# A change to a kernel

A Trainium2 kernel in Tile for eight cores. Each change is traced through the code before it is run; then its result is given, and at the end why.

## The reference

~~~python
import numpy as np
import jax
import jax.numpy as jnp
def _softmax(x, axis=-1):
    return jax.nn.softmax(x, axis=axis)
def _gelu(x):
    return jax.nn.gelu(x, approximate=True)
def _silu(x):
    return jax.nn.silu(x)
def _sigmoid(x):
    return jax.nn.sigmoid(x)
def _layernorm(x, axis=-1, eps=1e-05):
    m = jnp.mean(x, axis=axis, keepdims=True)
    v = jnp.var(x, axis=axis, keepdims=True)
    return (x - m) / jnp.sqrt(v + eps)
def _scatter_add(tgt, idx, src, axis=0):
    return tgt.at[idx].add(src)
def _segment_sum(src, seg, n):
    return jax.ops.segment_sum(src, seg, n)
kernel_name = 'mk_prb_d1_jaxref_r8_41c45a'
def setup_float32(seed: int=0):
    np.random.seed(seed)
    _w = jnp.asarray
    def _L0_attn_setup():
        import jax, jax.numpy as jnp
        import numpy as np
        D_MODEL = 128
        NUM_HEADS = 16
        HEAD_DIM = D_MODEL // NUM_HEADS
        BATCH = 64
        SEQ = 64
        def _rope(x):
            B, S, D = x.shape
            half = D // 2
            inv_freq = 1.0 / 10000.0 ** (jnp.arange(half, dtype=jnp.float32) / half)
            ang = jnp.arange(S, dtype=jnp.float32)[:, None] * inv_freq[None, :]
            cos, sin = (jnp.cos(ang), jnp.sin(ang))
            xe, xo = (x[..., 0::2], x[..., 1::2])
            out_e = xe * cos - xo * sin
            out_o = xe * sin + xo * cos
            return jnp.stack([out_e, out_o], axis=-1).reshape(B, S, D)
        key = jax.random.key(0)
        ks = jax.random.split(key, 9)
        s = 1.0 / np.sqrt(D_MODEL)
        return {'x': jax.random.normal(ks[0], (BATCH, SEQ, D_MODEL), dtype=jnp.float32), 'Wq': jax.random.normal(ks[1], (D_MODEL, D_MODEL), dtype=jnp.float32) * s, 'bq': jax.random.normal(ks[2], (D_MODEL,), dtype=jnp.float32) * s, 'Wk': jax.random.normal(ks[3], (D_MODEL, D_MODEL), dtype=jnp.float32) * s, 'bk': jax.random.normal(ks[4], (D_MODEL,), dtype=jnp.float32) * s, 'Wv': jax.random.normal(ks[5], (D_MODEL, D_MODEL), dtype=jnp.float32) * s, 'bv': jax.random.normal(ks[6], (D_MODEL,), dtype=jnp.float32) * s, 'Wo': jax.random.normal(ks[7], (D_MODEL, D_MODEL), dtype=jnp.float32) * s, 'bo': jax.random.normal(ks[8], (D_MODEL,), dtype=jnp.float32) * s}
    _L0_attn_in = _L0_attn_setup()
    def _L0_ffn_setup():
        import jax, jax.numpy as jnp
        import numpy as np
        FP8_MAX = 448.0
        def quant_fp8(x):
            amax = jnp.max(jnp.abs(x)).astype(jnp.float32)
            scale = jnp.minimum(FP8_MAX / jnp.maximum(amax, 1e-12), FP8_MAX)
            x_fp8 = jnp.clip(x * scale, -FP8_MAX, FP8_MAX).astype(jnp.float8_e4m3fn)
            return (x_fp8, 1.0 / scale)
        key = jax.random.key(0)
        k1, k2, k3 = jax.random.split(key, 3)
        B, S, IN, OUT = (4, 1024, 128, 128)
        input = jax.random.normal(k1, (B, S, IN), dtype=jnp.float32)
        bound = 1.0 / np.sqrt(IN)
        weight = jax.random.uniform(k2, (OUT, IN), dtype=jnp.float32, minval=-bound, maxval=bound)
        bias = jax.random.uniform(k3, (OUT,), dtype=jnp.float32, minval=-bound, maxval=bound)
        return {'input': input, 'weight': weight, 'bias': bias}
    _L0_ffn_in = _L0_ffn_setup()
    _d = {'L0_attn_x': _L0_attn_in['x'], 'L0_attn_Wq': _L0_attn_in['Wq'], 'L0_attn_bq': _L0_attn_in['bq'], 'L0_attn_Wk': _L0_attn_in['Wk'], 'L0_attn_bk': _L0_attn_in['bk'], 'L0_attn_Wv': _L0_attn_in['Wv'], 'L0_attn_bv': _L0_attn_in['bv'], 'L0_attn_Wo': _L0_attn_in['Wo'], 'L0_attn_bo': _L0_attn_in['bo'], 'L0_ffn_weight': _L0_ffn_in['weight'], 'L0_ffn_bias': _L0_ffn_in['bias']}
    _x0 = _d['L0_attn_x']
    _d['L0_attn_x'] = jax.random.normal(jax.random.fold_in(jax.random.key(0), 1), (32, 256, 128), dtype=_x0.dtype)
    del _x0
    return _d
def reference_float32(L0_attn_x, L0_attn_Wq, L0_attn_bq, L0_attn_Wk, L0_attn_bk, L0_attn_Wv, L0_attn_bv, L0_attn_Wo, L0_attn_bo, L0_ffn_weight, L0_ffn_bias):
    def _L0_attn_ref(x, Wq, bq, Wk, bk, Wv, bv, Wo, bo):
        import jax, jax.numpy as jnp
        import numpy as np
        D_MODEL = 128
        NUM_HEADS = 16
        HEAD_DIM = D_MODEL // NUM_HEADS
        BATCH = 64
        SEQ = 64
        def _rope(x):
            B, S, D = x.shape
            half = D // 2
            inv_freq = 1.0 / 10000.0 ** (jnp.arange(half, dtype=jnp.float32) / half)
            ang = jnp.arange(S, dtype=jnp.float32)[:, None] * inv_freq[None, :]
            cos, sin = (jnp.cos(ang), jnp.sin(ang))
            xe, xo = (x[..., 0::2], x[..., 1::2])
            out_e = xe * cos - xo * sin
            out_o = xe * sin + xo * cos
            return jnp.stack([out_e, out_o], axis=-1).reshape(B, S, D)
        B, S, D = x.shape
        q = _rope(x @ Wq.T + bq)
        k = _rope(x @ Wk.T + bk)
        v = x @ Wv.T + bv
        q = q.reshape(B, S, NUM_HEADS, HEAD_DIM).transpose(0, 2, 1, 3)
        k = k.reshape(B, S, NUM_HEADS, HEAD_DIM).transpose(0, 2, 1, 3)
        v = v.reshape(B, S, NUM_HEADS, HEAD_DIM).transpose(0, 2, 1, 3)
        scale = 1.0 / np.sqrt(HEAD_DIM)
        scores = jnp.einsum('bhqd,bhkd->bhqk', q, k) * scale
        attn = jax.nn.softmax(scores, axis=-1)
        vals = jnp.einsum('bhqk,bhkd->bhqd', attn, v)
        vals = vals.transpose(0, 2, 1, 3).reshape(B, S, D)
        return vals @ Wo.T + bo
    def _L0_ffn_ref(input, weight, bias):
        import jax, jax.numpy as jnp
        import numpy as np
        FP8_MAX = 448.0
        def quant_fp8(x):
            amax = jnp.max(jnp.abs(x)).astype(jnp.float32)
            scale = jnp.minimum(FP8_MAX / jnp.maximum(amax, 1e-12), FP8_MAX)
            x_fp8 = jnp.clip(x * scale, -FP8_MAX, FP8_MAX).astype(jnp.float8_e4m3fn)
            return (x_fp8, 1.0 / scale)
        prev_shape = input.shape
        x2d = input.reshape(-1, weight.shape[1])
        w_fp8, w_scale = quant_fp8(weight)
        x_fp8, x_scale = quant_fp8(x2d)
        acc = jnp.matmul(x_fp8.astype(jnp.float32), w_fp8.astype(jnp.float32).T)
        out2d = (acc * (x_scale * w_scale) + bias).astype(jnp.bfloat16)
        out = out2d.reshape(*prev_shape[:-1], weight.shape[0]).astype(input.dtype)
        return out
    x = L0_attn_x
    xn = _layernorm(x, axis=-1)
    x = x + _L0_attn_ref(xn, L0_attn_Wq, L0_attn_bq, L0_attn_Wk, L0_attn_bk, L0_attn_Wv, L0_attn_bv, L0_attn_Wo, L0_attn_bo) + _L0_ffn_ref(xn, L0_ffn_weight, L0_ffn_bias)
    return x
_drawn_inputs = setup_float32
def setup_float32(seed=0):
    import zlib
    import numpy as np
    out = dict(_drawn_inputs(seed))
    spreads = {}
    factors = {'L0_attn_bq': 6.245, 'L0_attn_bk': 8.0}
    for name, (base, spread) in spreads.items():
        noise = np.random.default_rng([zlib.crc32(name.encode()), seed]).standard_normal(out[name].shape)
        drawn = base * np.exp(spread * noise) if base else spread * noise
        out[name] = jnp.asarray(drawn.astype(out[name].dtype))
    for name, factor in factors.items():
        out[name] = (out[name] * factor).astype(out[name].dtype)
    return out
def setup_inputs():
    return {k: jnp.asarray(v).astype(jnp.bfloat16) for k, v in setup_float32(0).items()}
def reference(**inputs):
    out = reference_float32(**{k: v.astype(jnp.float32) for k, v in inputs.items()})
    return jax.tree.map(lambda v: v.astype(jnp.bfloat16), out)
~~~

## The kernel

This version passes the check below.

~~~python
import numpy as np
import concourse.bass as bass
import concourse.tile as tile
from concourse import mybir
from concourse.libnrt import (
    PhysicalAddress,
    get_dma_mask_from_physical,
    logical_to_physical_core_id,
)
DT = mybir.dt
AF = mybir.ActivationFunctionType
ALU = mybir.AluOpType
AX = mybir.AxisListType
ENG = mybir.EngineType
BF = DT.bfloat16
F32 = DT.float32
NB = 4
H = 16
VW = 10
SAFE = 1e18
EXP_SCALE = float(1.0 / np.sqrt(8.0))
VELT = float(2**20)
SUBN = float(1.5 * 2**14)
FMAX = 448.0
HOT = {2: 2, 4: 2, 5: 2, 6: 1, 9: 1, 10: 3, 11: 2, 12: 1, 13: 1, 14: 2, 15: 2, 16: 1, 17: 2, 18: 1, 19: 1, 20: 2, 21: 2}
def input_shard_spec():
    return {"L0_attn_x": (("core_a", "core_b", "hbm"), None, None)}
def _tables():
    import ml_dtypes
    d = np.arange(128)
    inv = 1.0 / 10000.0 ** ((d // 2).astype(np.float64) / 64.0)
    col = np.arange(256)
    pos = 2 * (col % 128) + col // 128
    ang = pos[None, :] * inv[:, None]
    sign = np.where(d % 2 == 0, -1.0, 1.0)[:, None]
    rope = np.stack([np.cos(ang), np.sin(ang) * sign], axis=1)
    ident = np.eye(128)
    perm = ident[:, d ^ 1]
    eye = np.concatenate([ident, perm], axis=1)
    mask = np.stack([((d % 32) // 8 == j) for j in range(4)], axis=1)
    bf = ml_dtypes.bfloat16
    return rope.astype(bf), eye.astype(bf), mask.astype(bf)
def kernel(tc, ins, outs):
    nc = tc.nc
    x = ins["L0_attn_x"]
    out = outs[0]
    rope_np, eye_np, mask_np = _tables()
    rope_d = nc.inline_tensor(np.concatenate([rope_np.reshape(128, 512), mask_np], axis=1), name="ropetab")
    eye_d = nc.inline_tensor(eye_np, name="eyetab")
    from contextlib import ExitStack
    with ExitStack() as es:
        cp = es.enter_context(tc.tile_pool(name="const", bufs=1))
        wk = es.enter_context(tc.tile_pool(name="work", bufs=2))
        pb = es.enter_context(tc.tile_pool(name="probs", bufs=6))
        ps_s = es.enter_context(tc.tile_pool(name="ps_s", bufs=2, space=bass.MemoryType.PSUM))
        ps_o = es.enter_context(tc.tile_pool(name="ps_o", bufs=1, space=bass.MemoryType.PSUM))
        ps_w = es.enter_context(tc.tile_pool(name="ps_w", bufs=1, space=bass.MemoryType.PSUM))
        every = cp.tile([1, 8], F32, name="every")
        flags = cp.tile([1, 8], F32, name="flags")
        recvx = cp.tile([128, 8, 1024], BF, name="recvx")
        recv = [cp.tile([128, 8, 256], BF, name=f"recv{b}") for b in range(NB)]
        with tc.collective(
            replica_groups=[list(range(8))],
            shared_outs=[every[:], flags[:], recvx[:]] + [r[:] for r in recv],
            sems=3 + NB,
        ) as cc:
            fallback = _body(tc, nc, ins, x, out, rope_d, eye_d, cp, wk, pb, ps_s, ps_o, ps_w, every, flags, recvx, recv, cc)
        fallback()
def _body(tc, nc, ins, x, out, rope_d, eye_d, cp, wk, pb, ps_s, ps_o, ps_w, every, flags, recvx, recv, cc):
    xt = cp.tile([128, NB, 2, 128], BF, name="xt")
    xv = x[:, :, :].rearrange("b (p i) d -> b p (i d)", i=2)
    eye = cp.tile([128, 256], BF, name="eye")
    ropem = cp.tile([128, 516], BF, name="ropem")
    wq = cp.tile([128, 128], BF, name="wq")
    wkk = cp.tile([128, 128], BF, name="wkk")
    wv = cp.tile([128, 128], BF, name="wv")
    wo = cp.tile([128, 128], BF, name="wo")
    wf = cp.tile([128, 128], BF, name="wf")
    bl = cp.tile([128, 4, 128], BF, name="bl")
    rb = cp.tile([128, 128], BF, name="rb")
    bvc = cp.tile([128, 1], BF, name="bvc")
    ones = cp.tile([128, 256], BF, name="ones")
    onef = cp.tile([1, 128], F32, name="onef")
    eps = cp.tile([128, 1], F32, name="eps")
    wT = cp.tile([128, 4, 128], BF, name="wT")
    wT2 = cp.tile([128, 2, 128], BF, name="wT2")
    st6 = cp.tile([128, NB * 2, 6], F32, name="st6")
    mv = cp.tile([128, NB * 2, 2], F32, name="mv")
    lnv = cp.tile([128, NB * 2], F32, name="lnv")
    rstd = cp.tile([128, NB * 2], F32, name="rstd")
    xn = cp.tile([128, NB * 2, 128], BF, name="xn")
    xT = cp.tile([128, NB, 256], BF, name="xT")
    qk = cp.tile([128, NB, 2, 256], BF, name="qk")
    qm = cp.tile([128, NB, 4, 256], BF, name="qm")
    vp = [cp.tile([128, 2, 544], BF, name=f"vp{b}") for b in range(NB)]
    onez = cp.tile([128, 160], BF, name="onez")
    amx = cp.tile([128, 2], F32, name="amx")
    ams = cp.tile([1, 2], F32, name="ams")
    scl = cp.tile([128, 8], F32, name="scl")
    wfq = cp.tile([128, 128], BF, name="wfq")
    wfT = cp.tile([128, 128], BF, name="wfT")
    wfb = cp.tile([128, 128], BF, name="wfb")
    fsc = cp.tile([128, 1], F32, name="fsc")
    xqT = cp.tile([128, NB, 256], BF, name="xqT")
    xb = cp.tile([128, NB, 2, 128], F32, name="xb")
    rz = cp.tile([128, NB, 256], F32, name="rz")
    lz = cp.tile([128, 256], F32, name="lz")
    zero = cp.tile([128, 1], F32, name="zero")
    outt = [cp.tile([128, 2, 128], BF, name=f"outt{b}") for b in range(NB)]
    warm = cp.tile([128, 256], BF, name="warm")
    row = cp.tile([1, 2], F32, name="row")
    bvb = cp.tile([128, 128], BF, name="bvb")
    bb = cp.tile([128, 1, 128], F32, name="bb")
    chk = cp.tile([128, NB], F32, name="chk")
    chkf = cp.tile([1, 1], F32, name="chkf")
    fl = cp.tile([1, 8], F32, name="fl")
    fls = cp.tile([1, 1], F32, name="fls")
    ok = cp.tile([1, 1], DT.int32, name="ok")
    onec = cp.tile([128, 1], F32, name="onec")
    def swap_bias():
        for m in range(2):
            sw = bl[0:1, 2:4, :].rearrange("p q (a two) -> p q a two", two=2)
            st = bl[0:1, 0:2, :].rearrange("p q (a two) -> p q a two", two=2)
            nc.gpsimd.tensor_copy(sw[:, :, :, m], st[:, :, :, 1 - m])
    nc.vector.memset(bl[:].rearrange("p a c -> p (a c)").bitcast(F32), 0.0)
    nc.sync.dma_start(out=xt[:, 0, :, :].rearrange("p i d -> p (i d)"), in_=xv[0])
    nc.sync.dma_start(out=eye[:], in_=eye_d[:, :])
    nc.sync.dma_start(out=wq[:], in_=ins["L0_attn_Wq"][:, :])
    nc.sync.dma_start(out=wkk[:], in_=ins["L0_attn_Wk"][:, :])
    nc.sync.dma_start(out=xt[:, 1, :, :].rearrange("p i d -> p (i d)"), in_=xv[1])
    nc.sync.dma_start(out=ropem[:], in_=rope_d[:, :])
    nc.sync.dma_start(out=wv[:], in_=ins["L0_attn_Wv"][:, :])
    nc.sync.dma_start(out=wo[:], in_=ins["L0_attn_Wo"][:, :])
    nc.sync.dma_start(out=xt[:, 2:NB, :, :].rearrange("p b i d -> p b (i d)"), in_=xv[2:NB].rearrange("b p c -> p b c"))
    nc.sync.dma_start(out=wf[:], in_=ins["L0_ffn_weight"][:, :])
    nc.vector.memset(warm[:], 1.0)
    nc.vector.memset(onec[:], 1.0)
    nc.vector.memset(eps[:], 1e-5)
    nc.vector.memset(onef[:], 1.0)
    nc.vector.memset(zero[:], 0.0)
    for b in range(2, NB):
        nc.gpsimd.memset(vp[b][:].rearrange("p k c -> p (k c)").bitcast(F32), 0.0)
    nc.gpsimd.dma_start(out=bl[0:1, 0, :], in_=ins["L0_attn_bq"][:].rearrange("(a d) -> a d", a=1))
    nc.gpsimd.dma_start(out=bl[0:1, 1, :], in_=ins["L0_attn_bk"][:].rearrange("(a d) -> a d", a=1))
    nc.gpsimd.memset(ones[:], 1.0)
    swap_bias()
    nc.gpsimd.memset(onez[:], 0.0)
    nc.gpsimd.memset(onez[:].rearrange("p (j c) -> p j c", c=40)[:, :, 0:8], 1.0)
    nc.gpsimd.memset(rb[:], 0.0)
    nc.gpsimd.dma_start(out=rb[0:1, :], in_=ins["L0_attn_bo"][:].rearrange("(a d) -> a d", a=1))
    nc.gpsimd.dma_start(out=rb[1:2, :], in_=ins["L0_ffn_bias"][:].rearrange("(a d) -> a d", a=1))
    nc.gpsimd.dma_start(out=bvc[:], in_=ins["L0_attn_bv"][:].rearrange("(p a) -> p a", a=1))
    ident = eye[:, 0:128]
    perm = eye[:, 128:256]
    cosb = ropem[:, 0:256].unsqueeze(1).broadcast_to([128, 2, 256])
    sinb = ropem[:, 256:512].unsqueeze(1).broadcast_to([128, 2, 256])
    mask = ropem[:, 512:516]
    nc.gpsimd.tensor_copy(bvb[:], bvc[:].broadcast_to([128, 128]))
    nc.gpsimd.memset(fl[:], 0.0)
    xt2 = xt[:].rearrange("p b i d -> p (b i d)")
    def arms():
        for arm in tc.SwitchCoreId([ENG.Pool, ENG.SP], n=256):
            rank = arm.logical % 8
            node = arm.node_id_4 & 1
            dst = logical_to_physical_core_id(arm.logical - rank, node, trn_type="TRN2")
            inc = 0
            for r in range(1, 8):
                src = logical_to_physical_core_id(arm.logical - rank + r, node, trn_type="TRN2")
                inc += bin(get_dma_mask_from_physical(src, dst)).count("1")
            def send(o, i, sem):
                pa = PhysicalAddress.from_phys(dst)
                cc.remote_dma(
                    o, i, remote_sem=cc.sems[sem], pid=pa.pnc, routing_id=pa.rid,
                    dma_engine_mask=get_dma_mask_from_physical(arm.pa.phys, dst),
                )
            yield rank, inc, send
    for rank, inc, send in arms():
        if rank == 0:
            nc.gpsimd.tensor_copy(recvx[:, 0, :], xt2)
        else:
            send(recvx[:, rank, :], xt2, 2 + NB)
    def pw_tile():
        return ps_w.tile([128, 512], F32, name="pw")
    def stats_dve(t0, t1):
        for t in range(t0, t1):
            nc.vector.bn_stats(st6[:, t, :], xt[:, t // 2, t % 2, :])
        for t in range(t0, t1):
            nc.vector.bn_aggr(mv[:, t, :], st6[:, t, :])
    def stats_act(t0, t1):
        nc.scalar.activation(lnv[:, t0:t1], mv[:, t0:t1, 1], AF.Ln, bias=eps[:])
        nc.scalar.activation(rstd[:, t0:t1], lnv[:, t0:t1], AF.Exp, scale=-0.5)
    def norm(dst, t):
        nc.vector.tensor_scalar(dst[:, t, :], xt[:, t // 2, t % 2, :], mv[:, t, 0:1], rstd[:, t : t + 1], ALU.subtract, ALU.mult)
    st = {}
    def tr_x(key, pw, bs):
        st[key] = pw
        for q, b in enumerate(bs):
            for i in range(2):
                nc.tensor.transpose(pw[:, 128 * q + 64 * i : 128 * q + 64 * i + 64].bitcast(BF), xn[:, 2 * b + i, :], ident)
    def ev_x(key, bs):
        nc.vector.tensor_copy(xT[:, bs[0] : bs[0] + len(bs), :].rearrange("p b c -> p (b c)"), st[key][:, 0 : 128 * len(bs)].bitcast(BF))
    def bias_mm(w, p=None, hot=0):
        st["p", w] = p = pw_tile() if p is None else p
        heat(p, hot)
        for z in range(2):
            nc.tensor.matmul(p[:, z * 256 : (z + 1) * 256], lhsT=bl[:, w + z, :], rhs=ones[:], start=z == 0, stop=False, skip_group_check=True)
    def proj_mm(b, w):
        p = st["p", w]
        for z in range(2):
            nc.tensor.matmul(p[:, z * 256 : (z + 1) * 256], lhsT=wT[:, w + z, :], rhs=xT[:, b, :], start=False, stop=True, skip_group_check=True)
    def rope_mul(w):
        st["t", w] = t = wk.tile([128, 2, 256], BF, name=f"t{w}")
        nc.vector.tensor_tensor(t[:], st["p", w][:].rearrange("p (z c) -> p z c", z=2), cosb if w == 0 else sinb, ALU.mult)
    def rope_add(b):
        nc.vector.tensor_tensor(qk[:, b], st["t", 0][:], st["t", 2][:], ALU.add)
    def qmask(b, j):
        nc.vector.tensor_scalar(qm[:, b, j, :], qk[:, b, 0, :], mask[:, j : j + 1], None, ALU.mult)
    def v_mm(b, pv=None):
        st["v"] = pv = pw_tile() if pv is None else pv
        for kt in range(2):
            nc.tensor.matmul(pv[:, kt * 128 : (kt + 1) * 128], lhsT=xT[:, b, kt * 128 : (kt + 1) * 128], rhs=wT2[:, 0, :], start=True, stop=True)
    def v_ev(b):
        dst = vp[b][:].rearrange("p k (j c) -> p k j c", c=136)[:, :, :, 0:128].rearrange("p k j (g w) -> p k j g w", w=32)[:, :, :, :, 0:8]
        nc.vector.tensor_copy(dst, st["v"][:, 0:256].rearrange("p (k g j d) -> p k j g d", k=2, g=4, j=4))
    def heat(pw, k=1, n=256):
        for _ in range(k):
            nc.tensor.matmul(pw[:, 512 - n : 512], lhsT=warm[:, 0:128], rhs=warm[:, 0:n], start=True, stop=True, skip_group_check=True)
    def split(k):
        b, r = divmod(k, 16)
        return b, r // 4, r % 4
    def s_mm(n):
        heads = list(range(3 * n, min(3 * n + 3, 64)))
        st["s", n] = s = ps_s.tile([128, 3, 512], F32, name="s")
        heat(s[:, 2], HOT.get(n, 0))
        for kt in range(2):
            for hh, k in enumerate(heads):
                b, j, g = split(k)
                r = 32 * g
                nc.tensor.matmul(s[:, hh, kt * 256 : kt * 256 + 256], lhsT=qk[r : r + 32, b, 1, kt * 128 : (kt + 1) * 128], rhs=qm[r : r + 32, b, j, :], start=True, stop=True)
    def s_exp(n):
        nh = min(3, 64 - 3 * n)
        p = pb.tile([128, 3, 512], BF, name="p")
        nc.scalar.activation(p[:, 0:nh, :], st.pop(("s", n))[:, 0:nh, :], AF.Exp, scale=EXP_SCALE)
        st["P", n] = p
    def pv(m, gs=range(4)):
        b, j, _ = split(4 * m)
        if j == 0 and b > 0 and gs[0] == 0:
            st["o", b] = ps_o.tile([128, 512], F32, name="o")
        o = st["o", b]
        for kt in range(2):
            for z in range(2):
                for g in gs:
                    n, hh = divmod(4 * m + g, 3)
                    w = onez[:, 32 * j : 32 * j + 32] if z else vp[b][:, kt, j * 128 + 32 * g : j * 128 + 32 * g + 32]
                    nc.tensor.matmul(
                        o[32 * g : 32 * g + 32, 256 * z : 256 * z + 256],
                        lhsT=w,
                        rhs=st["P", n][:, hh, kt * 256 : kt * 256 + 256],
                        start=j == 0 and kt == 0 and z == 0,
                        stop=j == 3 and kt == 1,
                        skip_group_check=True,
                        tile_position=(0, 32 * g),
                    )
    def amax_dve():
        nc.vector.tensor_reduce(amx[:, 0:1], xn[:].rearrange("p t d -> p (t d)"), AX.X, ALU.max, apply_absolute_value=True)
    def exchange():
        nc.gpsimd.tensor_reduce(ams[:], amx[:], AX.C, ALU.max)
        cc.remote_dma_broadcast_einops(every[:], ams[0:1, 0:1], remote_sem=cc.sems[0], repeat="R p f -> S p (R f)")
        cc.wait_inc(cc.sems[0], 16, acquire=[every[:]])
    def scale_row():
        nc.vector.tensor_reduce(row[:, 0:1], every[:], AX.X, ALU.max)
        nc.vector.tensor_copy(row[:, 1:2], ams[:, 1:2])
    def scale_mm():
        st["sc"] = st["v"][:, 256:258]
        nc.tensor.matmul(st["sc"][:, 0:2], lhsT=onef[:], rhs=row[:], start=True, stop=True)
    def scales():
        nc.vector.tensor_scalar(scl[:, 0:2], st["sc"][:, 0:2], 1e-12, None, ALU.max)
        nc.vector.reciprocal(scl[:, 2:4], scl[:, 0:2])
        nc.vector.tensor_scalar(scl[:, 0:2], scl[:, 2:4], FMAX, FMAX, ALU.mult, ALU.min)
        nc.vector.tensor_scalar(scl[:, 2:4], scl[:, 0:2], VELT, None, ALU.mult)
        nc.vector.reciprocal(scl[:, 4:6], scl[:, 0:2])
        nc.vector.tensor_tensor(fsc[:], scl[:, 4:5], scl[:, 5:6], ALU.mult)
    def tr_w():
        nc.tensor.transpose(st["bb"][:, 128:192].bitcast(BF), wf[:], ident)
    def ev_w():
        nc.vector.tensor_copy(wfb[:], st["bb"][:, 128:192].bitcast(BF))
    def quant(dst, src, n, k, tag, eng):
        d = wk.tile([128, n], F32, name=f"d{tag}")
        h = wk.tile([128, n], BF, name=f"h{tag}")
        r = wk.tile([128, n], BF, name=f"r{tag}")
        nc.vector.tensor_scalar(d[:], src, scl[:, k : k + 1], VELT - 1.0, ALU.mult, ALU.mult)
        nc.vector.scalar_tensor_tensor(h[:], src, scl[:, k + 2 : k + 3], d[:], ALU.mult, ALU.subtract)
        eng.tensor_scalar(r[:], h[:], SUBN, SUBN, ALU.add, ALU.subtract)
        eng.tensor_scalar(dst, r[:], -FMAX, FMAX, ALU.max, ALU.min)
    def quant_w():
        quant(wfq[:], wfb[:], 128, 1, "w", nc.vector)
        nc.vector.tensor_scalar(wfT[:], wfq[:], fsc[:], None, ALU.mult)
    def quant_x(b, eng):
        quant(xqT[:, b, :], xT[:, b, :], 256, 0, "x", eng)
    def bias_pe():
        st["bb"] = pw = pw_tile()
        nc.tensor.matmul(pw[:, 0:128], lhsT=bvb[:], rhs=wT2[:, 1, :], start=True, stop=False)
        nc.tensor.matmul(pw[:, 0:128], lhsT=ones[:, 0:128], rhs=rb[:], start=False, stop=True)
    def bias_ev():
        nc.vector.tensor_copy(bb[:, 0, :], st["bb"][:, 0:128])
        for b in range(NB):
            nc.gpsimd.tensor_tensor(xb[:, b], xt[:, b], bb[:].broadcast_to([128, 2, 128]), ALU.add)
    def fin_cp(b):
        st["oc", b] = oc = wk.tile([128, 512], F32, name="oc")
        nc.vector.tensor_copy(oc[:], st["o", b][:])
    def fin_ln(b, src=None):
        z = st["oc", b][:, 256:512] if src is None else src
        nc.scalar.activation(lz[:], z, AF.Ln)
    def fin_ex(b):
        nc.scalar.activation(rz[:, b, :], lz[:], AF.Exp, scale=-1.0)
    def fin_rc(b):
        nc.vector.reciprocal(rz[:, b, :], st["oc", b][:, 256:512])
    def fin_mul(b, src=None):
        st["vT", b] = vT = wk.tile([128, 256], BF, name="vT")
        o = st["oc", b][:, 0:256] if src is None else src
        nc.vector.tensor_tensor(vT[:], o, rz[:, b, :], ALU.mult)
    def fin_chk(b, src=None):
        z = st["oc", b][:, 256:512] if src is None else src
        t = wk.tile([128, 256], F32, name="ck")
        nc.vector.scalar_tensor_tensor(t[:], z, 1.0, rz[:, b, :], ALU.mult, ALU.add, accum_out=chk[:, b : b + 1])
    def chk_sum():
        c = pw_tile()
        nc.tensor.matmul(c[0:1, 0:NB], lhsT=onec[:], rhs=chk[:], start=True, stop=True)
        nc.vector.tensor_reduce(chkf[:], c[0:1, 0:NB], AX.X, ALU.add)
    def fin_f(b):
        st["f", b] = pw_tile()
        for i in range(2):
            nc.tensor.matmul(st["f", b][:, 128 * i : 128 * i + 128], lhsT=xqT[:, b, 128 * i : 128 * i + 128], rhs=wfT[:], start=i == 0, stop=False, skip_group_check=True)
    def fin_w(b):
        for i in range(2):
            nc.tensor.matmul(st["f", b][:, 128 * i : 128 * i + 128], lhsT=st["vT", b][:, 128 * i : 128 * i + 128], rhs=wT2[:, 1, :], start=False, stop=True, skip_group_check=True)
    def fin_o(b):
        nc.vector.tensor_tensor(outt[b][:].rearrange("p i d -> p (i d)"), st["f", b][:, 0:256], xb[:, b].rearrange("p i d -> p (i d)"), ALU.add)
    with tc.manual_schedule(engines={ENG.PE, ENG.DVE, ENG.Activation}):
        nc.scalar.preload_act_table_set("natural_log_exp_and_others")
        for b in range(2):
            nc.scalar.copy(vp[b][:].rearrange("p k c -> p (k c)").bitcast(F32), zero[:].broadcast_to([128, 544]))
        sa = ps_s.tile([128, 3, 512], F32, name="s")
        sb = ps_s.tile([128, 3, 512], F32, name="s")
        hp = ps_o.tile([128, 512], F32, name="o")
        heat(hp, 11)
        stats_dve(0, 2)
        stats_act(0, 2)
        tpv = sa[:, 0, 0:256].bitcast(BF).rearrange("p (a c) -> p a c", a=4)
        nc.tensor.transpose(tpv[:, 0, :], wq[:], ident)
        nc.tensor.transpose(tpv[:, 2, :], wq[:], perm)
        heat(hp, 1, 192)
        nc.tensor.transpose(tpv[:, 1, :], wkk[:], ident)
        nc.tensor.transpose(tpv[:, 3, :], wkk[:], perm)
        heat(hp, 3, 192)
        norm(xn, 0)
        norm(xn, 1)
        nc.scalar.copy(wT[:, 0:2, :], tpv[:, 0:2, :])
        nc.scalar.copy(wT[:, 2:4, :], tpv[:, 2:4, :])
        px = pw_tile()
        tr_x("x0", px, [0])
        bias_mm(0, sb[:, 0], 0)
        ev_x("x0", [0])
        proj_mm(0, 0)
        bias_mm(2, None, 0)
        proj_mm(0, 2)
        heat(hp, 12)
        stats_dve(2, 4)
        rope_mul(0)
        stats_act(2, 4)
        rope_mul(2)
        rope_add(0)
        qmask(0, 0)
        qmask(0, 1)
        s_mm(0)
        s_exp(0)
        s_mm(1)
        s_exp(1)
        norm(xn, 2)
        norm(xn, 3)
        tp2 = st["o", 0] = ps_o.tile([128, 512], F32, name="o")
        tp2v = tp2[:, 128:256].bitcast(BF).rearrange("p (a c) -> p a c", a=2)
        nc.tensor.transpose(tp2v[:, 0, :], wv[:], ident)
        nc.tensor.transpose(tp2v[:, 1, :], wo[:], ident)
        tr_x("x1", tp2, [1])
        bias_mm(0, None, 2)
        ev_x("x1", [1])
        nc.vector.tensor_copy(wT2[:], tp2v)
        qmask(0, 2)
        proj_mm(1, 0)
        v_mm(0, tp2[:, 256:512])
        rope_mul(0)
        v_ev(0)
        qmask(0, 3)
        bg = {n: [] for n in range(40)}
        L = lambda f, *a: (lambda: f(*a))
        def at(n, *fs):
            bg[n] += fs
        pre = {n: [] for n in range(40)}
        def pe(n, *fs):
            pre[n] += fs
        def prep(b, s):
            pe(s, L(bias_mm, 0), L(proj_mm, b, 0))
            at(s, L(rope_mul, 0))
            pe(s + 1, L(bias_mm, 2), L(proj_mm, b, 2))
            at(s + 1, L(rope_mul, 2), L(rope_add, b), L(qmask, b, 0))
            pe(s + 2, L(v_mm, b))
        pe(0, L(bias_mm, 2), L(proj_mm, 1, 2))
        at(0, L(rope_mul, 2), L(rope_add, 1), L(qmask, 1, 0), L(qmask, 1, 1))
        at(1, L(v_mm, 1), L(qmask, 1, 2), L(qmask, 1, 3), L(v_ev, 1))
        at(1, L(stats_dve, 4, 8))
        at(2, L(stats_act, 4, 8))
        at(3, L(norm, xn, 4), L(norm, xn, 5), L(norm, xn, 6), L(norm, xn, 7))
        at(4, lambda: tr_x("x2", pw_tile(), [2, 3]), L(ev_x, "x2", [2, 3]))
        at(6, L(fin_cp, 0))
        prep(2, 5)
        at(7, L(fin_ln, 0), L(qmask, 2, 1), L(v_ev, 2), L(qmask, 2, 2), L(qmask, 2, 3))
        pe(8, L(bias_pe), L(tr_w))
        at(8, L(fin_ex, 0), lambda: nc.vector.tensor_reduce(amx[:, 1:2], wf[:], AX.X, ALU.max, apply_absolute_value=True), L(amax_dve), L(exchange), L(ev_w), L(bias_ev))
        at(9, L(fin_mul, 0), L(fin_chk, 0))
        prep(3, 9)
        at(10, L(scale_row))
        pe(11, L(scale_mm))
        at(11, L(fin_cp, 1), L(qmask, 3, 1), L(scales), L(v_ev, 3), L(qmask, 3, 2))
        at(12, L(qmask, 3, 3), L(quant_w), L(quant_x, 0, nc.gpsimd), L(quant_x, 1, nc.gpsimd))
        at(13, L(fin_rc, 1))
        at(14, L(quant_x, 2, nc.gpsimd), L(fin_mul, 1), L(fin_chk, 1))
        pe(15, L(fin_f, 0), L(fin_w, 0))
        at(15, L(fin_o, 0))
        at(16, L(fin_cp, 2), L(quant_x, 3, nc.gpsimd))
        pe(17, L(fin_f, 1), L(fin_w, 1))
        at(17, L(fin_rc, 2), L(fin_o, 1))
        at(18, L(fin_mul, 2), L(fin_chk, 2))
        at(19, L(fin_f, 2), L(fin_w, 2), L(fin_o, 2))
        at(20, L(fin_f, 3))
        NU = 22
        for n in range(NU):
            if n + 2 < NU:
                s_mm(n + 2)
            for f in pre[n]:
                f()
            for m in range(16):
                if (4 * m + 3) // 3 == n and m < 15:
                    pv(m)
            if n == 20:
                pv(15, range(0, 3))
            if n == 21:
                pv(15, range(3, 4))
            if n + 2 < NU:
                s_exp(n + 2)
            for f in bg[n]:
                f()
        fin_ln(3, st["o", 3][:, 256:512])
        fin_ex(3)
        fin_mul(3, st["o", 3][:, 0:256])
        fin_w(3)
        fin_o(3)
        fin_chk(3, st["o", 3][:, 256:512])
        chk_sum()
    ov = out[:, :, :].rearrange("(r b) (p i) d -> b p r (i d)", b=NB, i=2)
    for rank, inc, send in arms():
        if rank == 0:
            for b in range(NB):
                nc.sync.dma_start(out=ov[b][:, 0, :], in_=outt[b][:].rearrange("p i d -> p (i d)"))
                cc.wait_inc(cc.sems[1 + b], inc, acquire=[recv[b][:]])
                nc.sync.dma_start(out=ov[b][:, 1:8, :], in_=recv[b][:, 1:8, :])
            cc.wait_inc(cc.sems[1 + NB], inc, acquire=[flags[:]])
            nc.gpsimd.tensor_copy(fl[:, 1:8], flags[:, 1:8])
            nc.gpsimd.tensor_copy(fl[:, 0:1], chkf[:])
            cc.wait_inc(cc.sems[2 + NB], inc, acquire=[recvx[:]])
        else:
            for b in range(NB):
                send(recv[b][:, rank, :], outt[b][:].rearrange("p i d -> p (i d)"), 1 + b)
            send(flags[0:1, rank : rank + 1], chkf[:], 1 + NB)
    nc.vector.tensor_reduce(fls[:], fl[:], AX.X, ALU.add)
    nc.vector.tensor_scalar(ok[:], fls[:], SAFE, None, ALU.is_le)
    def guarded(i):
        xf = wk.tile([128, 2, 128], BF, name="xf")
        xfv = xf[:].rearrange("p i d -> p (i d)")
        nc.sync.dma_start(out=xfv, in_=recvx[:].rearrange("p r c -> p (r c)")[:, bass.ds(i * 256, 256)])
        s6 = wk.tile([128, 2, 6], F32, name="g6")
        mvf = wk.tile([128, 2, 2], F32, name="gmv")
        rs = wk.tile([128, 2], F32, name="grs")
        xnf = wk.tile([128, 2, 128], BF, name="gxn")
        for t in range(2):
            nc.vector.bn_stats(s6[:, t, :], xf[:, t, :])
            nc.vector.bn_aggr(mvf[:, t, :], s6[:, t, :])
        nc.scalar.activation(rs[:], mvf[:, :, 1], AF.Ln, bias=eps[:])
        nc.scalar.activation(rs[:], rs[:], AF.Exp, scale=-0.5)
        for t in range(2):
            nc.vector.tensor_scalar(xnf[:, t, :], xf[:, t, :], mvf[:, t, 0:1], rs[:, t : t + 1], ALU.subtract, ALU.mult)
        pt = pw_tile()
        for t in range(2):
            nc.tensor.transpose(pt[:, 64 * t : 64 * t + 64].bitcast(BF), xnf[:, t, :], ident)
        nc.vector.tensor_copy(xT[:, 0, :], pt[:, 0:128].bitcast(BF))
        for w in (0, 2):
            bias_mm(w)
            proj_mm(0, w)
            rope_mul(w)
        rope_add(0)
        for j in range(4):
            qmask(0, j)
        v_mm(0)
        v_ev(0)
        quant_x(0, nc.vector)
        o = ps_o.tile([128, 512], F32, name="o")
        for k in range(16):
            j, g = divmod(k, 4)
            r = 32 * g
            s = ps_s.tile([128, 3, 512], F32, name="s")
            mx = wk.tile([128, 2], F32, name="gmx")
            zz = wk.tile([128, 2], F32, name="gz")
            p = wk.tile([128, 512], F32, name="gp")
            pn = wk.tile([128, 512], BF, name="gpn")
            pT = wk.tile([128, 512], BF, name="gpT")
            for t in range(2):
                nc.tensor.matmul(s[:, 0, t * 256 : t * 256 + 256], lhsT=qm[r : r + 32, 0, j, t * 128 : t * 128 + 128], rhs=qk[r : r + 32, 0, 1, :], start=True, stop=True)
            nc.vector.tensor_reduce(mx[:], s[:, 0, :].rearrange("p (t c) -> p t c", t=2), AX.X, ALU.max)
            nc.vector.tensor_scalar(mx[:], mx[:], -EXP_SCALE, None, ALU.mult)
            for t in range(2):
                nc.scalar.activation(p[:, t * 256 : t * 256 + 256], s[:, 0, t * 256 : t * 256 + 256], AF.Exp, bias=mx[:, t : t + 1], scale=EXP_SCALE, accum_out=zz[:, t : t + 1])
            nc.vector.reciprocal(zz[:], zz[:])
            for t in range(2):
                nc.vector.tensor_scalar(pn[:, t * 256 : t * 256 + 256], p[:, t * 256 : t * 256 + 256], zz[:, t : t + 1], None, ALU.mult)
            for kt in range(2):
                for t in range(2):
                    c = 64 * (2 * kt + t)
                    nc.tensor.transpose(s[:, 1, c : c + 64].bitcast(BF), pn[:, t * 256 + kt * 128 : t * 256 + kt * 128 + 128], ident)
            nc.vector.tensor_copy(pT[:], s[:, 1, 0:256].bitcast(BF))
            for kt in range(2):
                nc.tensor.matmul(o[r : r + 32, 0:256], lhsT=vp[0][:, kt, j * 128 + r : j * 128 + r + 32], rhs=pT[:, kt * 256 : kt * 256 + 256], start=j == 0 and kt == 0, stop=j == 3 and kt == 1, skip_group_check=True, tile_position=(0, r))
        st["vT", 0] = vT = wk.tile([128, 256], BF, name="vT")
        nc.vector.tensor_copy(vT[:], o[:, 0:256])
        fin_f(0)
        fin_w(0)
        of = wk.tile([128, 2, 128], BF, name="gof")
        t = wk.tile([128, 2, 128], F32, name="gt")
        nc.vector.tensor_tensor(t[:], xf[:], bb[:].broadcast_to([128, 2, 128]), ALU.add)
        nc.vector.tensor_tensor(of[:].rearrange("p i d -> p (i d)"), st["f", 0][:, 0:256], t[:].rearrange("p i d -> p (i d)"), ALU.add)
        nc.sync.dma_start(out=out[:, :, :].rearrange("b (p i) d -> b p (i d)", i=2)[bass.ds(i, 1)].rearrange("b p c -> p (b c)"), in_=of[:].rearrange("p i d -> p (i d)"))
    def fallback():
        v = nc.values_load(ok[0:1, 0:1], min_val=0, max_val=1)
        with tc.If(v == 0):
            with tc.For_i(0, 8 * NB, 1) as i:
                guarded(i)
    return fallback
~~~

## The check

Each version is built for the chip and then run in the instruction-level simulator with its race detector on. The run must end, and the outputs must be finite and agree with the reference within bounds. A version can fail by a data race, a semaphore race, a deadlock, NaN or inf, wrong values, a read of memory that it has not written, or a refusal by the build. The simulator fills memory that was never written with NaN and refuses most reads of bytes that still belong to an earlier tile. Tile gives a tile its slot at its first write; tiles of one tag take their slots in the order in which the code first writes them, while other ready work may be reordered; a deadlock over slots is found when the kernel is built. The race detector takes semaphore waits and drains, with what follows from them, as order. Queue order serves between TensorE's matmuls and transposes, except in the row-tile case below; on another engine it does not order a compute instruction's write after an earlier compute instruction's read, whatever the distance. It also counts as data races, when nothing orders them, two engines on one PSUM bank and 32-partition quadrant, reads included; two matmuls from different row tiles of one tiling mode into one bank and quadrant; and two Pool instructions in which different Q7 cores both read or both write the same 16 partitions, the cores being counted from each operand's start partition. A wait on an engine's compute instruction covers its earlier compute instructions. Most reads of SBUF or PSUM bytes last written under another tensor's name are refused, padding included.

## Change 1, to the kernel above

~~~diff
--- before.py
+++ after.py
@@ -55,7 +55,7 @@
         ps_s = es.enter_context(tc.tile_pool(name="ps_s", bufs=2, space=bass.MemoryType.PSUM))
         ps_o = es.enter_context(tc.tile_pool(name="ps_o", bufs=1, space=bass.MemoryType.PSUM))
         ps_w = es.enter_context(tc.tile_pool(name="ps_w", bufs=1, space=bass.MemoryType.PSUM))
-        every = cp.tile([1, 8], F32, name="every")
+        every = cp.tile([1, 16], F32, name="every")
         flags = cp.tile([1, 8], F32, name="flags")
         recvx = cp.tile([128, 8, 1024], BF, name="recvx")
         recv = [cp.tile([128, 8, 256], BF, name=f"recv{b}") for b in range(NB)]
@@ -83,7 +83,7 @@
     onef = cp.tile([1, 128], F32, name="onef")
     eps = cp.tile([128, 1], F32, name="eps")
     wT = cp.tile([128, 4, 128], BF, name="wT")
-    wT2 = cp.tile([128, 2, 128], BF, name="wT2")
+    wT2 = cp.tile([128, 3, 128], BF, name="wT2")
     st6 = cp.tile([128, NB * 2, 6], F32, name="st6")
     mv = cp.tile([128, NB * 2, 2], F32, name="mv")
     lnv = cp.tile([128, NB * 2], F32, name="lnv")
@@ -94,12 +94,13 @@
     qm = cp.tile([128, NB, 4, 256], BF, name="qm")
     vp = [cp.tile([128, 2, 544], BF, name=f"vp{b}") for b in range(NB)]
     onez = cp.tile([128, 160], BF, name="onez")
-    amx = cp.tile([128, 2], F32, name="amx")
-    ams = cp.tile([1, 2], F32, name="ams")
+    amx = cp.tile([128, 3], F32, name="amx")
+    ams = cp.tile([1, 3], F32, name="ams")
     scl = cp.tile([128, 8], F32, name="scl")
     wfq = cp.tile([128, 128], BF, name="wfq")
     wfT = cp.tile([128, 128], BF, name="wfT")
-    wfb = cp.tile([128, 128], BF, name="wfb")
+    wfb = wT2[:, 2, :]
+    ckacc = cp.tile([128, 256], F32, name="ckacc")
     fsc = cp.tile([128, 1], F32, name="fsc")
     xqT = cp.tile([128, NB, 256], BF, name="xqT")
     xb = cp.tile([128, NB, 2, 128], F32, name="xb")
@@ -111,7 +112,7 @@
     row = cp.tile([1, 2], F32, name="row")
     bvb = cp.tile([128, 128], BF, name="bvb")
     bb = cp.tile([128, 1, 128], F32, name="bb")
-    chk = cp.tile([128, NB], F32, name="chk")
+    chk = cp.tile([128, 2], F32, name="chk")
     chkf = cp.tile([1, 1], F32, name="chkf")
     fl = cp.tile([1, 8], F32, name="fl")
     fls = cp.tile([1, 1], F32, name="fls")
@@ -129,9 +130,9 @@
     nc.sync.dma_start(out=wkk[:], in_=ins["L0_attn_Wk"][:, :])
     nc.sync.dma_start(out=xt[:, 1, :, :].rearrange("p i d -> p (i d)"), in_=xv[1])
     nc.sync.dma_start(out=ropem[:], in_=rope_d[:, :])
+    nc.sync.dma_start(out=xt[:, 2:NB, :, :].rearrange("p b i d -> p b (i d)"), in_=xv[2:NB].rearrange("b p c -> p b c"))
     nc.sync.dma_start(out=wv[:], in_=ins["L0_attn_Wv"][:, :])
     nc.sync.dma_start(out=wo[:], in_=ins["L0_attn_Wo"][:, :])
-    nc.sync.dma_start(out=xt[:, 2:NB, :, :].rearrange("p b i d -> p b (i d)"), in_=xv[2:NB].rearrange("b p c -> p b c"))
     nc.sync.dma_start(out=wf[:], in_=ins["L0_ffn_weight"][:, :])
     nc.vector.memset(warm[:], 1.0)
     nc.vector.memset(onec[:], 1.0)
@@ -181,9 +182,12 @@
             send(recvx[:, rank, :], xt2, 2 + NB)
     def pw_tile():
         return ps_w.tile([128, 512], F32, name="pw")
-    def stats_dve(t0, t1):
+    def stats_bn(t0, t1):
         for t in range(t0, t1):
             nc.vector.bn_stats(st6[:, t, :], xt[:, t // 2, t % 2, :])
+    def stats_dve(t0, t1, bn=True):
+        if bn:
+            stats_bn(t0, t1)
         for t in range(t0, t1):
             nc.vector.bn_aggr(mv[:, t, :], st6[:, t, :])
     def stats_act(t0, t1):
@@ -213,8 +217,8 @@
         nc.vector.tensor_tensor(t[:], st["p", w][:].rearrange("p (z c) -> p z c", z=2), cosb if w == 0 else sinb, ALU.mult)
     def rope_add(b):
         nc.vector.tensor_tensor(qk[:, b], st["t", 0][:], st["t", 2][:], ALU.add)
-    def qmask(b, j):
-        nc.vector.tensor_scalar(qm[:, b, j, :], qk[:, b, 0, :], mask[:, j : j + 1], None, ALU.mult)
+    def qmask(b, j, eng=nc.vector):
+        eng.tensor_scalar(qm[:, b, j, :], qk[:, b, 0, :], mask[:, j : j + 1], None, ALU.mult)
     def v_mm(b, pv=None):
         st["v"] = pv = pw_tile() if pv is None else pv
         for kt in range(2):
@@ -261,15 +265,16 @@
                         skip_group_check=True,
                         tile_position=(0, 32 * g),
                     )
-    def amax_dve():
-        nc.vector.tensor_reduce(amx[:, 0:1], xn[:].rearrange("p t d -> p (t d)"), AX.X, ALU.max, apply_absolute_value=True)
+    def amax(c):
+        src = wf[:] if c == 2 else xn[:, 4 * c : 4 * c + 4, :].rearrange("p t d -> p (t d)")
+        nc.vector.tensor_reduce(amx[:, c : c + 1], src, AX.X, ALU.max, apply_absolute_value=True)
     def exchange():
         nc.gpsimd.tensor_reduce(ams[:], amx[:], AX.C, ALU.max)
-        cc.remote_dma_broadcast_einops(every[:], ams[0:1, 0:1], remote_sem=cc.sems[0], repeat="R p f -> S p (R f)")
+        cc.remote_dma_broadcast_einops(every[:], ams[0:1, 0:2], remote_sem=cc.sems[0], repeat="R p f -> S p (R f)")
         cc.wait_inc(cc.sems[0], 16, acquire=[every[:]])
     def scale_row():
         nc.vector.tensor_reduce(row[:, 0:1], every[:], AX.X, ALU.max)
-        nc.vector.tensor_copy(row[:, 1:2], ams[:, 1:2])
+        nc.vector.tensor_copy(row[:, 1:2], ams[:, 2:3])
     def scale_mm():
         st["sc"] = st["v"][:, 256:258]
         nc.tensor.matmul(st["sc"][:, 0:2], lhsT=onef[:], rhs=row[:], start=True, stop=True)
@@ -280,10 +285,6 @@
         nc.vector.tensor_scalar(scl[:, 2:4], scl[:, 0:2], VELT, None, ALU.mult)
         nc.vector.reciprocal(scl[:, 4:6], scl[:, 0:2])
         nc.vector.tensor_tensor(fsc[:], scl[:, 4:5], scl[:, 5:6], ALU.mult)
-    def tr_w():
-        nc.tensor.transpose(st["bb"][:, 128:192].bitcast(BF), wf[:], ident)
-    def ev_w():
-        nc.vector.tensor_copy(wfb[:], st["bb"][:, 128:192].bitcast(BF))
     def quant(dst, src, n, k, tag, eng):
         d = wk.tile([128, n], F32, name=f"d{tag}")
         h = wk.tile([128, n], BF, name=f"h{tag}")
@@ -298,7 +299,7 @@
     def quant_x(b, eng):
         quant(xqT[:, b, :], xT[:, b, :], 256, 0, "x", eng)
     def bias_pe():
-        st["bb"] = pw = pw_tile()
+        st["bb"] = pw = st["v"][:, 256:384]
         nc.tensor.matmul(pw[:, 0:128], lhsT=bvb[:], rhs=wT2[:, 1, :], start=True, stop=False)
         nc.tensor.matmul(pw[:, 0:128], lhsT=ones[:, 0:128], rhs=rb[:], start=False, stop=True)
     def bias_ev():
@@ -319,14 +320,22 @@
         st["vT", b] = vT = wk.tile([128, 256], BF, name="vT")
         o = st["oc", b][:, 0:256] if src is None else src
         nc.vector.tensor_tensor(vT[:], o, rz[:, b, :], ALU.mult)
-    def fin_chk(b, src=None):
-        z = st["oc", b][:, 256:512] if src is None else src
+    def fin_chk(b):
+        z = st["oc", b][:, 256:512]
+        if b == 0:
+            nc.gpsimd.tensor_tensor(ckacc[:], z, rz[:, b, :], ALU.add)
+        else:
+            t = wk.tile([128, 256], F32, name="ck")
+            nc.gpsimd.tensor_tensor(t[:], z, rz[:, b, :], ALU.add)
+            nc.gpsimd.tensor_tensor(ckacc[:], ckacc[:], t[:], ALU.add)
+    def chk_red():
+        nc.vector.tensor_reduce(chk[:, 0:1], ckacc[:], AX.X, ALU.add)
+    def chk_last(z):
         t = wk.tile([128, 256], F32, name="ck")
-        nc.vector.scalar_tensor_tensor(t[:], z, 1.0, rz[:, b, :], ALU.mult, ALU.add, accum_out=chk[:, b : b + 1])
-    def chk_sum():
+        nc.vector.scalar_tensor_tensor(t[:], z, 1.0, rz[:, 3, :], ALU.mult, ALU.add, accum_out=chk[:, 1:2])
         c = pw_tile()
-        nc.tensor.matmul(c[0:1, 0:NB], lhsT=onec[:], rhs=chk[:], start=True, stop=True)
-        nc.vector.tensor_reduce(chkf[:], c[0:1, 0:NB], AX.X, ALU.add)
+        nc.tensor.matmul(c[0:1, 0:2], lhsT=onec[:], rhs=chk[:], start=True, stop=True)
+        nc.vector.tensor_reduce(chkf[:], c[0:1, 0:2], AX.X, ALU.add)
     def fin_f(b):
         st["f", b] = pw_tile()
         for i in range(2):
@@ -368,6 +377,7 @@
         stats_dve(2, 4)
         rope_mul(0)
         stats_act(2, 4)
+        stats_bn(4, 6)
         rope_mul(2)
         rope_add(0)
         qmask(0, 0)
@@ -379,16 +389,17 @@
         norm(xn, 2)
         norm(xn, 3)
         tp2 = st["o", 0] = ps_o.tile([128, 512], F32, name="o")
-        tp2v = tp2[:, 128:256].bitcast(BF).rearrange("p (a c) -> p a c", a=2)
+        tp2v = tp2[:, 128:320].bitcast(BF).rearrange("p (a c) -> p a c", a=3)
         nc.tensor.transpose(tp2v[:, 0, :], wv[:], ident)
         nc.tensor.transpose(tp2v[:, 1, :], wo[:], ident)
+        nc.tensor.transpose(tp2v[:, 2, :], wf[:], ident)
         tr_x("x1", tp2, [1])
         bias_mm(0, None, 2)
         ev_x("x1", [1])
         nc.vector.tensor_copy(wT2[:], tp2v)
         qmask(0, 2)
         proj_mm(1, 0)
-        v_mm(0, tp2[:, 256:512])
+        v_mm(0, tp2[:, 0:256])
         rope_mul(0)
         v_ev(0)
         qmask(0, 3)
@@ -400,39 +411,29 @@
         def pe(n, *fs):
             pre[n] += fs
         def prep(b, s):
-            pe(s, L(bias_mm, 0), L(proj_mm, b, 0))
-            at(s, L(rope_mul, 0))
-            pe(s + 1, L(bias_mm, 2), L(proj_mm, b, 2))
-            at(s + 1, L(rope_mul, 2), L(rope_add, b), L(qmask, b, 0))
-            pe(s + 2, L(v_mm, b))
+            at(s, L(bias_mm, 0), L(proj_mm, b, 0), L(rope_mul, 0))
+            at(s + 1, L(bias_mm, 2), L(proj_mm, b, 2), L(rope_mul, 2), L(rope_add, b), L(qmask, b, 0))
+            at(s + 2, L(v_mm, b))
         pe(0, L(bias_mm, 2), L(proj_mm, 1, 2))
         at(0, L(rope_mul, 2), L(rope_add, 1), L(qmask, 1, 0), L(qmask, 1, 1))
-        at(1, L(v_mm, 1), L(qmask, 1, 2), L(qmask, 1, 3), L(v_ev, 1))
-        at(1, L(stats_dve, 4, 8))
-        at(2, L(stats_act, 4, 8))
-        at(3, L(norm, xn, 4), L(norm, xn, 5), L(norm, xn, 6), L(norm, xn, 7))
-        at(4, lambda: tr_x("x2", pw_tile(), [2, 3]), L(ev_x, "x2", [2, 3]))
-        at(6, L(fin_cp, 0))
-        prep(2, 5)
-        at(7, L(fin_ln, 0), L(qmask, 2, 1), L(v_ev, 2), L(qmask, 2, 2), L(qmask, 2, 3))
-        pe(8, L(bias_pe), L(tr_w))
-        at(8, L(fin_ex, 0), lambda: nc.vector.tensor_reduce(amx[:, 1:2], wf[:], AX.X, ALU.max, apply_absolute_value=True), L(amax_dve), L(exchange), L(ev_w), L(bias_ev))
-        at(9, L(fin_mul, 0), L(fin_chk, 0))
-        prep(3, 9)
-        at(10, L(scale_row))
-        pe(11, L(scale_mm))
-        at(11, L(fin_cp, 1), L(qmask, 3, 1), L(scales), L(v_ev, 3), L(qmask, 3, 2))
-        at(12, L(qmask, 3, 3), L(quant_w), L(quant_x, 0, nc.gpsimd), L(quant_x, 1, nc.gpsimd))
-        at(13, L(fin_rc, 1))
-        at(14, L(quant_x, 2, nc.gpsimd), L(fin_mul, 1), L(fin_chk, 1))
-        pe(15, L(fin_f, 0), L(fin_w, 0))
-        at(15, L(fin_o, 0))
-        at(16, L(fin_cp, 2), L(quant_x, 3, nc.gpsimd))
-        pe(17, L(fin_f, 1), L(fin_w, 1))
-        at(17, L(fin_rc, 2), L(fin_o, 1))
-        at(18, L(fin_mul, 2), L(fin_chk, 2))
-        at(19, L(fin_f, 2), L(fin_w, 2), L(fin_o, 2))
+        at(1, L(v_mm, 1), L(bias_pe), L(stats_dve, 6, 8), L(stats_dve, 4, 6, False), L(stats_act, 4, 8), L(v_ev, 1), L(bias_ev), L(qmask, 1, 2), L(qmask, 1, 3))
+        at(2, L(amax, 2), L(norm, xn, 4), L(norm, xn, 5), L(norm, xn, 6), L(norm, xn, 7))
+        at(3, lambda: tr_x("x2", pw_tile(), [2, 3]), L(ev_x, "x2", [2, 3]), L(amax, 0))
+        at(4, L(bias_mm, 0), L(proj_mm, 2, 0), L(rope_mul, 0), L(amax, 1), L(exchange))
+        at(5, L(bias_mm, 2), L(proj_mm, 2, 2), L(rope_mul, 2), L(fin_cp, 0), L(rope_add, 2), L(qmask, 2, 0))
+        at(6, L(v_mm, 2), L(qmask, 2, 1), L(v_ev, 2), L(qmask, 2, 2, nc.gpsimd), L(qmask, 2, 3, nc.gpsimd))
+        at(7, L(fin_ln, 0), L(bias_mm, 0), L(proj_mm, 3, 0), L(rope_mul, 0))
+        at(8, L(fin_ex, 0), L(bias_mm, 2), L(proj_mm, 3, 2), L(rope_mul, 2), L(scale_row), L(rope_add, 3), L(qmask, 3, 0))
+        at(9, L(v_mm, 3), L(scale_mm), L(scales), L(v_ev, 3), L(qmask, 3, 1, nc.gpsimd), L(fin_mul, 0), L(fin_chk, 0), L(quant_w), L(quant_x, 0, nc.gpsimd))
+        at(10, L(fin_cp, 1), L(quant_x, 1, nc.gpsimd), L(qmask, 3, 2, nc.gpsimd))
+        at(11, L(quant_x, 2, nc.gpsimd), L(qmask, 3, 3, nc.gpsimd))
+        at(12, L(fin_rc, 1), L(fin_mul, 1), L(fin_chk, 1), L(quant_x, 3, nc.gpsimd))
+        at(13, L(fin_f, 0), L(fin_w, 0), L(fin_o, 0))
+        at(15, L(fin_f, 1), L(fin_w, 1), L(fin_cp, 2), L(fin_o, 1))
+        at(16, L(fin_rc, 2), L(fin_mul, 2), L(fin_chk, 2))
+        at(18, L(fin_f, 2), L(fin_w, 2), L(fin_o, 2), L(chk_red))
         at(20, L(fin_f, 3))
+        late = {4: 7, 8: 12}
         NU = 22
         for n in range(NU):
             if n + 2 < NU:
@@ -440,7 +441,7 @@
             for f in pre[n]:
                 f()
             for m in range(16):
-                if (4 * m + 3) // 3 == n and m < 15:
+                if late.get(m, (4 * m + 3) // 3) == n and m < 15:
                     pv(m)
             if n == 20:
                 pv(15, range(0, 3))
@@ -455,8 +456,7 @@
         fin_mul(3, st["o", 3][:, 0:256])
         fin_w(3)
         fin_o(3)
-        fin_chk(3, st["o", 3][:, 256:512])
-        chk_sum()
+        chk_last(st["o", 3][:, 256:512])
     ov = out[:, :, :].rearrange("(r b) (p i) d -> b p r (i d)", b=NB, i=2)
     for rank, inc, send in arms():
         if rank == 0:
~~~

### Trace

1. The hunks in the diff's order.
 - `every` becomes [1,16] F32 and is the shared out for semaphore 0.
 - `wT2` becomes [128,3,128]; `amx` [128,3]; `ams` [1,3]; `wfb = wT2[:, 2, :]`; new `ckacc` [128,256] F32; `chk` [128,2].
 - The load of `xt[:, 2:NB]` moves ahead of `wv` and `wo`.
 - `stats_bn` is split from `stats_dve`; `qmask` takes an engine; `amax(c)` replaces `amax_dve`.
 - `exchange` sends `ams[0:1, 0:2]`; `scale_row` takes `ams[:, 2:3]`.
 - `tr_w` and `ev_w` go; a third transpose into `tp2` comes.
 - `bias_pe` writes `st["v"][:, 256:384]`.
 - `fin_chk` moves to Pool and adds into `ckacc`; `chk_red` and `chk_last` are new.
 - `v_mm(0)` moves to `tp2[:, 0:256]`; the background schedule is rewritten; `late = {4: 7, 8: 12}`.

2. `every`: eight ranks each send [1,2], and `repeat="R p f -> S p (R f)"` gives 8*2 = 16 columns, matching [1,16]. `wait_inc(cc.sems[0], 16)` is unchanged; does doubling the bytes change the increment? The count 16 went with a one-element row; a two-element row is still one DMA per sender, and the Trainium skill states that a completion increments by 16 whatever the number of engines used. `scale_row` reduces all sixteen columns. Columns 0 and 1 are the two halves of the xn maximum, column 2 the weight maximum, so `row` holds the same two numbers as before.

3. `tp2` columns, in F32 words of one 2 KiB bank. `tp2[:, 128:320].bitcast(BF)` is 384 BF elements, a=3, c=128: `wv` at words 128-191, `wo` 192-255, `wf` 256-319. `tr_x("x1")` takes words 0-127. Then `v_mm(0, tp2[:, 0:256])` writes words 0-255, over x1, `wv` and `wo`. Are they evacuated? `ev_x("x1")` and `tensor_copy(wT2[:], tp2v)` stand before it in program order, and Tile tracks the write after the read. `v_mm` itself reads `wT2[:, 0]`, so it also waits for that copy by data. `st["v"]` is then `tp2[:, 0:256]`; `bias_pe` would slice 256:384 of it, but step 6 checks which `st["v"]` is current.

4. `wfb` is now an AP, and `quant_w` uses `wfb[:]`, which is a slice of an AP of shape [128,128]. It is written by the `wT2` copy under the name `wT2`, at the prologue, and read at bg 9. Is `wf` present for the PE transpose? It is DMA-loaded last and the transpose waits on it. `wT2[:, 0]` and `[:, 1]` keep their positions for `v_mm`, `bias_pe` and `fin_w`.

5. Statistics order. `stats_bn(4, 6)` in the prologue writes st6 rows 4-5 from xt batch 2. bg 1: `stats_dve(6, 8)` does bn and aggr for 6-7, then `stats_dve(4, 6, False)` aggregates 4-5, then `stats_act(4, 8)` reads mv 4-7. Every row is written before its read. bg 2 normalises 4-7, and bg 3 transposes them into a pw tile: q=0,1 gives words 0-255, and `ev_x` reads 0:256. This covers both batches.

6. The single pw slot (bufs=1), traced in order. Prologue: the last `bias_mm(0, None, 2)` tile for batch 1, read by `rope_mul(0)`. pre 0: `bias_mm(2)`, read by `rope_mul(2)` in bg 0. bg 1: `v_mm(1)` takes a tile; `bias_pe` writes 256:384 of it; `v_ev(1)` reads 0:256; `bias_ev` reads `st["bb"][:, 0:128]`. bg 3: tr_x tile. bg 4: tile for p0, read by `rope_mul(0)`. bg 5: p2. bg 6: `v_mm(2)`, `v_ev(2)`. bg 7, bg 8: p0 and p2 for batch 3. bg 9: `v_mm(3)`, `scale_mm` at 256:258, `scales`, `v_ev(3)`. bg 13: `fin_f(0)`, `fin_w(0)`, `fin_o(0)`. bg 15 and bg 18 are the same for 1 and 2. bg 20: `fin_f(3)`, completed after the loop, and only then `chk_last` takes `c`. No tile is used after the next tile's first write, so no slot cycle shows.

7. Accumulation bits in the bg 1 bank. `v_mm` uses start=True, stop=True for each half; `bias_pe` starts with start=True then accumulates with start=False at 0:128 of the slice. No other start lies between the two, so the bits set by the first stand and the second adds. `scale_mm` and `v_mm` never accumulate, and start clears bits, not data, by the Trainium skill's PSUM page. `bias_pe` lacks `skip_group_check`, but every earlier group in that tile is closed with stop=True.

8. `bias_pe` inputs at bg 1: `bvb` is written by Pool from `bvc`, `rb` by memset and DMAs, both in the preamble. `wT2[:, 1]` is from the prologue. `bias_ev` writes `xb` on Pool from `bb` and `xt`; `bb` is an SBUF copy, so Pool touches no PSUM.

9. `fin_chk` on Pool: z is `st["oc", b][:, 256:512]`, SBUF, and `rz` is SBUF; legal. Only b = 0, 1, 2 are called, so `st["oc", 3]` is never needed. Tag `oc` has two slots, with fin_cp 0, 1, 2 at bg 5, 10, 15; the third waits for oc 0's readers `fin_ln(0)`, `fin_mul(0)`, Pool `fin_chk(0)`, all earlier in code. Pool's `ckacc` in-place add runs on the same partitions and cores; Tile orders the dependence. Does Pool stall behind the exchange? `exchange` puts a Pool wait at bg 4, followed by Pool `qmask(2,2)` and `qmask(2,3)` from bg 6. Those feed `s_mm` for batch 2, units from n = 13 on. The wait needs the other cores' sends, whose sources are their own bg 2-4, not anything behind the wait; no cycle.

10. qmask deadlines. Batch 2 heads k = 32-47: unit 10 covers 30-32, issued by `s_mm(10)` at n = 8. `qmask(2,0)` bg 5, the rest bg 6: earlier. Batch 3 begins k = 48 in unit 16, issued at n = 14; masks end at bg 11. Batch 1, k = 16 in unit 5, issued at n = 3; masks end at bg 1. `qk[:, 2]` is added at bg 5. Is `qmask`'s default `eng=nc.vector` fine in `guarded`? It is the same engine as before.

11. `late` and the PSUM tag o (bufs=1). m = 4 normally runs at n = 6, now n = 7; m = 5 (4*5+3)//3 = 7, so loop order 4, 5 holds. m = 3 is at n = 5, `fin_cp(0)` in bg 5 follows it. m = 8: normally 11, now 12; m = 9 is 13. m = 7 at n = 10, then `fin_cp(1)` in bg 10. m = 11 at n = 15, `fin_cp(2)` bg 15; m = 12 at n = 17. `probs` has six slots: pv(4) reads P 5 and 6; at n = 7 the `s_exp(9)` follows pv. Tile P[n] reuses P[n-6]: P 11, written at n = 9, needs P 5, read by pv(4) at n = 7. pv(8) reads P 10, 11 at n = 12; P 16 comes at n = 14. Both precede.
 vp deadlines: pv(8) at n = 12 with `v_ev(2)` bg 6; pv(12) with `v_ev(3)` bg 9.

12. `quant_x` at bg 9-12, tags `dx`, `hx`, `rx` with two slots, written in code order. `scl` comes from `scales` in the same bg 9 before `quant_w`. `fin_f(0)` at bg 13 needs `xqT[:, 0]` and `wfT`; both stand before. `fin_mul(0)`'s `vT` (two slots): vT 0 bg 9, vT 1 bg 12, vT 2 bg 16 after `fin_w(0)` at bg 13; vT 3 after `fin_w(1)` at bg 15. `lz` is rewritten only at the end.

13. Check value. `chk` column 0 from `chk_red` (bg 18, after `fin_chk(2)`), column 1 from `chk_last`; both columns written before the matmul. The sum still covers z + 1/z of four batches, so an inf or NaN reaches `fls`. `chk_last`'s z is PSUM `st["o", 3]` and `rz` is SBUF: one PSUM input. On that bank, `fin_ln(3)` on ACT and DVE's `fin_mul` are ordered through `rz`.

14. SBUF: `ckacc` adds 1 KiB, and the 256 bytes that `wfb` frees go to `wT2`; small. The riskiest new access is `v_mm(0)` overwriting the weight transposes in `tp2`, closed by `nc.vector.tensor_copy(wT2[:], tp2v)` ahead of it; next is the Pool wait at bg 4, closed by step 9. No fault was found; the forecast is a pass, with residual doubt over Pool's longer queue.

Verdict before the run: it passes the check (chance of passing: 77 in 100).

### Result

The version passed the check.

## Why change 1 passed

A near version gave wrong values:

~~~text
AssertionError: relative error 1.597407e+00 > 2e-2
assert 1.5974074134472611 < 0.02
~~~

From that version to this one:

~~~diff
--- before.py
+++ after.py
@@ -390,5 +390,5 @@
         norm(xn, 3)
         tp2 = st["o", 0] = ps_o.tile([128, 512], F32, name="o")
-        tp2v = tp2[:, 64:256].bitcast(BF).rearrange("p (a c) -> p a c", a=3)
+        tp2v = tp2[:, 128:320].bitcast(BF).rearrange("p (a c) -> p a c", a=3)
         nc.tensor.transpose(tp2v[:, 0, :], wv[:], ident)
         nc.tensor.transpose(tp2v[:, 1, :], wo[:], ident)
@@ -400,5 +400,5 @@
         qmask(0, 2)
         proj_mm(1, 0)
-        v_mm(0, tp2[:, 256:512])
+        v_mm(0, tp2[:, 0:256])
         rope_mul(0)
         v_ev(0)
~~~

The easiest place to break is the `tp2` bank, which now holds three weight transposes beside the transposed tokens of batch 1. `tr_x("x1", tp2, [1])` writes words 0-63 and 64-127. `tp2[:, 128:320]` puts `wv` at 128-191, `wo` at 192-255 and `wf` at 256-319, so none overlaps. `v_mm(0, tp2[:, 0:256])` then reuses words whose contents `ev_x` and `tensor_copy(wT2[:], tp2v)` have already copied out; it also reads `wT2[:, 0]`.

The near version used `tp2[:, 64:256]`, which put `wv` at 64-127. The second half of `tr_x` comes after the weight transposes and before the copy to `wT2`, so it replaced that block. `wT2[:, 0]` then held normalised tokens of batch 1 instead of transposed `Wv`, and every `v_mm` of the main path multiplied by them. All of it is written, finite and ordered, so no race or NaN appears, only the relative error 1.597407e+00. The rule comes from the code: two separate results on the same partitions of one tile need disjoint columns until the earlier one is read. The Trainium skill's PSUM page adds that such a transpose overwrites and never accumulates. The message names no operand. The second hunk only moves `v_mm(0)` from words 256-511 to words 0-255: in the near version it overlapped nothing, and here it overwrites only results already copied out, so the first hunk alone removes the fault.

The trace in hindsight. Right. Step 3 decided it: its ranges, x1 at 0-127 and `wv` at 128-191, are disjoint, though it and step 14 discussed only the later `v_mm` overwrite.

Step 2 is false in "a completion increments by 16": the 16 here is 8 senders adding 2 each to `cc.sems[0]`, whatever the row's size.

Step 9 is false in "`exchange` puts a Pool wait at bg 4" as far as its `wait_inc` goes: without `block_collective=True`, `wait_inc` executes nothing and later accesses of `every`, first `scale_row`, wait. Pool's `qmask(2,2)` and `qmask(2,3)` are not held by it. Step 14 repeats the error when it ranks "the Pool wait at bg 4" as the next risk.

The pass settles the doubt over Pool's queue in the simulator; timing on a chip is not run.

To carry over. When a change packs another transpose into a shared PSUM tile, list the word range of every result in that tile, including the unchanged `tr_x` writes, and check that none is overwritten before its copy out.
